# A change to a kernel

A Trainium2 kernel in raw Bass. Each change is traced through the code before it is run; then its result is given, and at the end why.

## The inputs

From the reference program:

~~~python
kernel_name = 'mk_cond_resid_d2_seqx_r2_25264b'
_drawn_inputs = setup_inputs
def setup_inputs(seed: int=0):
    np.random.seed(seed)
    _w = jnp.asarray
    def _rec_inputs():
        import jax
        import jax.numpy as jnp
        _rk = jax.random.key(seed)
        x = -7.109e-05 + 0.9999 * jax.random.normal(jax.random.fold_in(_rk, 1), (32, 512, 512), jnp.float32)
        _lenS = 512 - jax.random.randint(jax.random.fold_in(_rk, 7), (32,), 0, max(1, 512 // 4) + 1, jnp.int32)
        _lenS2 = 512 - jax.random.randint(jax.random.fold_in(_rk, 8), (32,), 0, max(1, 512 // 4) + 1, jnp.int32)
        itok_B_0_8 = jax.random.randint(jax.random.fold_in(_rk, 11), (32,), 0, 9, jnp.int32)
        itok_B_0_30 = jax.random.randint(jax.random.fold_in(_rk, 12), (32,), 0, 31, jnp.int32)
        return (x, itok_B_0_8, itok_B_0_30)
    x, itok_B_0_8, itok_B_0_30 = _rec_inputs()
    def _L0_cond_setup():
        import jax, jax.numpy as jnp
        import numpy as np
        LN_EPS = 1e-05
        key = jax.random.key(seed)
        ks = jax.random.split(key, 8)
        B, S, H, A, L = (32, 1024, 512, 128, 10)
        return {'hidden_states': jax.random.normal(ks[0], (B, S, H), dtype=jnp.float32), 'language_ids': jax.random.randint(ks[1], (B,), 0, L, dtype=jnp.int64), 'W1': jax.random.normal(ks[2], (L, H, A), dtype=jnp.float32) * (1.0 / np.sqrt(H)), 'b1': jnp.zeros((L, A), dtype=jnp.float32), 'W2': jax.random.normal(ks[3], (L, A, H), dtype=jnp.float32) * (1.0 / np.sqrt(A)), 'b2': jnp.zeros((L, H), dtype=jnp.float32), 'gamma': jnp.ones((L, H), dtype=jnp.float32), 'beta': jnp.zeros((L, H), dtype=jnp.float32)}
    _L0_cond_all = _L0_cond_setup()
    _L0_cond_in = {k: v for k, v in _L0_cond_all.items() if k in ('W1', 'b1', 'W2', 'b2', 'gamma', 'beta')}
    del _L0_cond_all
    def _L1_cond_setup():
        import jax, jax.numpy as jnp
        import numpy as np
        C, I, O = (32, 512, 512)
        B, T = (64, 256)
        key = jax.random.key(seed)
        kx, kc, kw, kb = jax.random.split(key, 4)
        x = jax.random.normal(kx, (B, T, I), dtype=jnp.float32)
        cat_ids = jax.random.randint(kc, (B,), 0, C)
        W = 0.02 * jax.random.normal(kw, (C, I, O), dtype=jnp.float32)
        b = jnp.zeros((C, O), dtype=jnp.float32)
        return {'x': x, 'cat_ids': cat_ids, 'W': W, 'b': b}
    _L1_cond_all = _L1_cond_setup()
    _L1_cond_in = {k: v for k, v in _L1_cond_all.items() if k in ('W', 'b')}
    del _L1_cond_all
    return {'x': x, 'itok_B_0_8': itok_B_0_8, 'itok_B_0_30': itok_B_0_30, 'L0_cond_W1': _L0_cond_in['W1'], 'L0_cond_b1': _L0_cond_in['b1'], 'L0_cond_W2': _L0_cond_in['W2'], 'L0_cond_b2': _L0_cond_in['b2'], 'L0_cond_gamma': _L0_cond_in['gamma'], 'L0_cond_beta': _L0_cond_in['beta'], 'L1_cond_W': _L1_cond_in['W'], 'L1_cond_b': _L1_cond_in['b']}
def setup_inputs(seed=0):
    import zlib
    import numpy as np
    out = dict(_drawn_inputs(seed))
    spreads = {'L0_cond_b1': (0.0, 0.1),
     'L0_cond_b2': (0.0, 0.1),
     'L0_cond_gamma': (1.0, 0.2),
     'L0_cond_beta': (0.0, 0.1),
     'L1_cond_b': (0.0, 0.1)}
    factors = {}
    for name, (base, spread) in spreads.items():
        noise = np.random.default_rng([zlib.crc32(name.encode()), seed]).standard_normal(out[name].shape)
        drawn = base * np.exp(spread * noise) if base else spread * noise
        out[name] = jnp.asarray(drawn.astype(out[name].dtype))
    for name, factor in factors.items():
        out[name] = (out[name] * factor).astype(out[name].dtype)
    return out
~~~

## The kernel

This version passes the check below. Parts that the changes do not touch are left out, as marked.

~~~python
import concourse.bass as bass
from concourse import mybir
from contextlib import ExitStack
ROUND = 6
class Step:
    def __init__(self, h, p):
        self.h, self.p = h, p
        self.b, self.x = p % 2, p % 3
    def sample(self, back):
        return ROUND * self.h + (self.p - back)
    def pairs(self, back):
        return ROUND // 2 * self.h + (self.p - back) // 2
    def count(self, per, back, more):
        return (ROUND * per) * self.h + (per * (self.p - back) + more)
    def since(self, k):
        return ROUND * self.h + self.p >= k if isinstance(self.h, int) else k <= 2 + ROUND
    def last(self, s):
        return isinstance(self.h, int) and ROUND * self.h + self.p == s
def adapter_then_conditional_linear(nc, x, lang_ids, cat_ids, W1, b1, W2, b2, gamma, beta, W, b, out):
    F32 = mybir.dt.float32
    F32R = mybir.dt.float32r
    I32 = mybir.dt.int32
    ALU = mybir.AluOpType
    ACT = mybir.ActivationFunctionType
    S, T, H = x.shape
    L, _, A = W1.shape
    G = W.shape[0]
    P = 128
    NT = T // P
    NC = H // P
    NP = 2 * NC + 1
    NS = 3
    EPS = 1e-5
    assert A == P and NT == 4 and NC == 4 and S % ROUND == 2 and S > 2 * ROUND
    NQ, SQ = 4, 32
    NB = T // SQ
# ... lines 37 to 41 left out
    def quad(n):
        return slice(n * SQ, (n + 1) * SQ)
    ctx = ExitStack()
    with ctx:
        def sb(name, shape, dt=F32):
            return ctx.enter_context(nc.sbuf_tensor(name, shape, dt))
        def bank(name):
            return ctx.enter_context(nc.psum_tensor(name, [P, 512], F32))
        def sem(name):
            return ctx.enter_context(nc.semaphore(name))
# ... lines 52 to 57 left out
        params = [sb(f"params{i}", [P, NP]) for i in range(2)]
        x_quad = [sb(f"x_quad{i}", [P, NB, NC * SQ]) for i in range(2)]
        xT = [sb(f"xT{i}", [P, NC, T]) for i in range(3)]
# ... lines 61 to 66 left out
        hT_hi = sb("hT_hi", [P, T], F32R)
        hT_lo = sb("hT_lo", [P, T], F32R)
# ... lines 69 to 74 left out
        rstd = sb("rstd", [P, NT])
        neg_mean_rstd = sb("neg_mean_rstd", [P, NT])
        norm = sb("norm", [P, NT, H])
        x1T_hi = [sb(f"x1T_hi{i}", [P, NC, T], F32R) for i in range(2)]
        x1T_lo = [sb(f"x1T_lo{i}", [P, NC, T], F32R) for i in range(2)]
        w_hi = [sb(f"w_hi{i}", [P, NC, H], F32R) for i in range(2)]
        w_lo = [sb(f"w_lo{i}", [P, NC, H], F32R) for i in range(2)]
# ... lines 82 to 87 left out
        param_rows = norm[0:L, :, :]
        param_table = sb("param_table", [P, L, NP])
        y_bank = [bank(f"y_bank{i}") for i in range(2)]
        n_bank = [bank(f"n_bank{i}") for i in range(2)]
        d_bank = [bank(f"d_bank{i}") for i in range(2)]
        o_bank = [bank(f"o_bank{i}") for i in range(2)]
        neg_mean_copy, var_eps, newton, newton2 = (d_bank[1][:, n * NT:(n + 1) * NT] for n in range(4))
        def first_xT_bank(c):
            return [*n_bank, *o_bank][c]
        def norm_bank(k, c):
            return y_bank[c - 2] if c >= 2 and not k.since(2) else n_bank[c % 2]
        def by_chunk(k):
            return k.since(3) and not k.last(S)
        def down_bank(t):
            return [d_bank[1], *y_bank, d_bank[0]][t]
        lang_in = sem("lang_in")
        cat_in = sem("cat_in")
        rows_in = sem("rows_in")
        first_x_in = [sem(f"first_x_in{t}") for t in range(NT - 1)]
        first_b1_in = sem("first_b1_in")
        xq_in = [sem(f"xq_in{i}") for i in range(2)]
        x_in = [sem(f"x_in{i}") for i in range(2)]
        w1_in = [sem(f"w1_in{i}") for i in range(2)]
        w2_in = [sem(f"w2_in{i}") for i in range(2)]
        b2_in = [sem(f"b2_in{i}") for i in range(2)]
        params_in = [sem(f"params_in{i}") for i in range(2)]
# ... lines 114 to 117 left out
        first_xT_turned = sem("first_xT_turned")
# ... lines 119 to 121 left out
        linear_done = sem("linear_done")
        w2_hi_done = sem("w2_hi_done")
        norm_done = sem("norm_done")
# ... lines 125 to 127 left out
        h_hi_done = sem("h_hi_done")
# ... lines 129 to 132 left out
        xT_done = sem("xT_done")
        x1_done = sem("x1_done")
        x1_lo_done = sem("x1_lo_done")
# ... lines 136 to 138 left out
        stat_done = sem("stat_done")
        rstd_only_done = sem("rstd_only_done")
        rstd_done = sem("rstd_done")
        out_done = sem("out_done")
        ident_done = sem("ident_done")
        w2_lo_done = sem("w2_lo_done")
        diag_done = sem("diag_done")
        x_b2_done = sem("x_b2_done")
        w_lo_done = sem("w_lo_done")
        w1_hi_done = sem("w1_hi_done")
        xs_hi_done = sem("xs_hi_done")
        w1_lo_done = sem("w1_lo_done")
        xs_lo_done = sem("xs_lo_done")
        OUT_CREDIT = 2
        STORE_CREDIT = 16
        block = ctx.enter_context(nc.Block())
        @block.sync
        def _(sp):
            def sample_id(which, s, count):
                return sp.value_load(ids[0:1, which, bass.ds(s, 1)], min_val=0, max_val=count - 1)
            def load_x_quads(s, p, quads=(0, 1)):
                for n in quads:
                    sp.dma_start(x_quad[p][quad(n), :, :],
                                 x_quads[bass.ds(s, 1), n].rearrange("o j b f -> j (o b) f")
                                 ).then_inc(xq_in[p], 16)
            def load_x(s, p):
                sp.dma_start(x_tok[p][:, :, :], x_rows[bass.ds(s, 1)].rearrange("o p t h -> p (o t) h")
                             ).then_inc(x_in[p], 16)
            def load_w1(lang, p):
                sp.dma_start(w1_raw[p][:, :, :], w1_rows[bass.ds(lang, 1)].rearrange("o p c a -> p (o c) a")
                             ).then_inc(w1_in[p], 16)
            def load_w2(lang, p):
                sp.dma_start(w2_raw[p][:, :], W2[bass.ds(lang, 1)].rearrange("o a h -> (o a) h")
                             ).then_inc(w2_in[p], 16)
            def load_b2(lang, p):
                sp.dma_start(b2_bc[p][:, :], b2[bass.ds(lang, 1)].to_broadcast([P, H])
                             ).then_inc(b2_in[p], 16)
            def load_params(lang, p):
                sp.dma_start(params[p][:, :], param_table[:, bass.ds(lang, 1), :].rearrange("p o n -> p (o n)")
                             ).then_inc(params_in[p], 16)
            def load_w(g, p):
                sp.dma_start(w_raw[p][:, :, :], w_rows[bass.ds(g, 1)].rearrange("o p c h -> p (o c) h")
                             ).then_inc(w_in[p], 16)
            def load_b(g, p):
                sp.dma_start(b_bc[p][:, :], b[bass.ds(g, 1)].to_broadcast([P, H])).then_inc(b_in[p], 16)
            def store(k, back, half, lo=0, hi=2):
                sp.wait_ge(out_done, k.count(NT, back, 2 * half + hi + OUT_CREDIT))
                dst = out_rows[bass.ds(k.sample(back), 1)].rearrange("o p t h -> p (o t) h")
                sp.dma_start(dst[:, 2 * half + lo:2 * half + hi, :], out_half[half][:, lo:hi, :]
                             ).then_inc(stored[half], 16)
            def step(h, p, quads=True, loads=True, w_load=True, turn=True, linear=True):
                k = Step(h, p)
                p, q = k.b, 1 - k.b
                if loads:
                    lang = sample_id(0, k.sample(-1), L)
                if w_load:
                    cat_w = sample_id(1, k.sample(0), G)
                if turn:
                    cat_b = sample_id(1, k.sample(1), G)
                if quads:
                    sp.wait_ge(xT_done, k.count(NC, 0, NC))
                    load_x_quads(k.sample(-2), p)
                if loads:
                    sp.wait_ge(sq_done, k.count(NT, 0, 0))
                    load_w1(lang, q)
                    load_w2(lang, q)
                if w_load:
                    if k.since(2):
                        sp.wait_ge(w_lo_done, k.count(NC, 1, 0))
                    load_w(cat_w, p)
                if loads:
                    load_b2(lang, q)
                    load_x(k.sample(-1), q)
                if turn:
                    if k.since(2):
                        sp.wait_ge(out_done, k.count(NT, 2, OUT_CREDIT))
                    load_b(cat_b, q)
                if linear:
                    store(k, 2, 0)
                if loads:
                    sp.wait_ge(x1_lo_done, k.count(NC, 0, 0))
                    load_params(lang, q)
                if linear:
                    store(k, 2, 1)
            sp.dma_start(ids[0:1, 0, :], lang_ids.rearrange("(o s) -> o s", o=1)).then_inc(lang_in, 16)
            sp.dma_start(x_tok[0][:, 0, :], x_rows[0, :, 0, :]).then_inc(first_x_in[0], 16)
            sp.dma_start(x_tok[0][:, 2, :], x_rows[0, :, 2, :]).then_inc(first_x_in[2], 16)
            sp.dma_start(ids[0:1, 1, :], cat_ids.rearrange("(o s) -> o s", o=1)).then_inc(cat_in, 16)
            sp.wait_ge(lang_in, 16)
            lang0 = sample_id(0, 0, L)
            load_w1(lang0, 0)
            load_b2(lang0, 0)
            load_w2(lang0, 0)
            sp.dma_start(params[0][:, 2 * NC:NP], b1[bass.ds(lang0, 1)].rearrange("o a -> a o")
                         ).then_inc(first_b1_in, 16)
            load_x(1, 1)
            lang1 = sample_id(0, 1, L)
            load_b2(lang1, 1)
            load_w1(lang1, 1)
            load_w2(lang1, 1)
            sp.wait_ge(cat_in, 16)
            load_w(sample_id(1, 0, G), 0)
            sp.wait_ge(table_done, 1)
            sp.dma_start(params[0][:, 0:2 * NC],
                         param_table[:, bass.ds(lang0, 1), 0:2 * NC].rearrange("p o n -> p (o n)")
                         ).then_inc(params_in[0], 16)
            load_params(lang1, 1)
            load_x_quads(2, 0, range(NQ))
            step(0, 1, linear=False)
            for p in range(2, 2 + ROUND):
                step(0, p)
            with sp.Fori(1, S // ROUND - 1) as h:
                for p in range(2, 2 + ROUND):
                    step(h, p)
# ... lines 253 to 258 left out
            store(last, 2, 1, 0, 1)
            store(last, 2, 1, 1, 2)
            sp.wait_ge(stored[0], 16 * S + STORE_CREDIT)
            sp.wait_ge(stored[1], 16 * (S + 1) + STORE_CREDIT)
        @block.gpsimd
        def _(pool):
            pool.memset(ident[:, :], 0.0).then_inc(ident_done, 1)
            pool.memset(eps[:, :], EPS).then_inc(ident_done, 1)
            pool.wait_ge(ident_done, 2)
            pool.affine_select(out=ident[:, :], in_=ident[:, :], compare_op=ALU.not_equal, fill=1.0,
                               base=0, pattern=[[-1, P]], channel_multiplier=1).then_inc(ident_done, 1)
            def low_w2(p, count):
                pool.wait_ge(w2_hi_done, count)
                pool.tensor_tensor(w2_lo[p][:, :], w2_raw[p][:, :], w2_hi[p][:, :].bitcast(F32),
                                   ALU.subtract).then_inc(w2_lo_done, 1)
            def low_w1(k):
                pool.wait_ge(w1_hi_done, k.count(1, 1, 0))
                pool.tensor_tensor(w1_lo[:, :, :], w1_raw[1 - k.b][:, 0:NS, :], w1_hi[:, :, :].bitcast(F32),
                                   ALU.subtract).then_inc(w1_lo_done, 1)
            def low_xs(k):
                pool.wait_ge(xs_hi_done, k.count(1, 1, 0))
                for c in range(NS):
                    pool.tensor_tensor(xs_lo[:, c, :], xT[(k.x + 1) % 3][:, c, :], xs_hi[:, c, :].bitcast(F32),
                                       ALU.subtract).then_inc(xs_lo_done, 1)
            def step(h, p, adapter=True, turn=True, follow=True):
                k = Step(h, p)
                p, q = k.b, 1 - k.b
                def plus_identity():
                    pool.wait_ge(w_in[q], 16 * k.pairs(1) + 16)
                    raw = w_raw[q][:, :, :]
                    blocks = bass.AP(raw.tensor, raw.offset, [[NC * H, P], [H + 1, NC], [NC, P]])
                    pool.tensor_tensor(blocks, blocks,
                                       ident[:, :].rearrange("p (o n) -> p o n", o=1).to_broadcast([P, NC, P]),
                                       ALU.add).then_inc(diag_done, 1)
                def plus_b2(t):
                    if t == 0:
                        pool.wait_ge(x_in[p], 16 * k.pairs(0) + 16)
                        pool.wait_ge(b2_in[p], 16 * k.pairs(0) + 16)
                        if not k.since(2):
                            pool.wait_ge(first_xT_turned, k.count(NC, 0, NC))
                    pool.tensor_tensor(x_tok[p][:, t, :], x_tok[p][:, t, :], b2_bc[p][:, :],
                                       ALU.add).then_inc(x_b2_done, 1)
                def low_w(c):
                    if c % 2 == 0:
                        pool.wait_ge(w_hi_done, k.count(2, 1, c // 2 + 1))
                    pool.tensor_tensor(w_lo[q][:, c, :], w_raw[q][:, c, :],
                                       w_hi[q][:, c, :].bitcast(F32), ALU.subtract).then_inc(w_lo_done, 1)
                if not k.since(2):
                    plus_b2(0)
                    plus_b2(1)
                    if turn:
                        low_w2(1, 2)
                    plus_b2(2)
                    plus_b2(3)
                    if turn:
                        plus_identity()
                        for c in range(NC):
                            low_w(c)
                else:
                    if turn:
                        plus_identity()
                    if adapter:
                        plus_b2(0)
                        plus_b2(1)
                    if turn:
                        low_w(0)
                        low_w(1)
                    if adapter:
                        plus_b2(2)
                        plus_b2(3)
                    if turn:
                        low_w(2)
                        low_w(3)
                if follow:
                    low_w2(q, k.count(1, -1, 1))
                    if k.since(2):
                        low_w1(k)
                        low_xs(k)
# ... lines 337 to 348 left out
        def _(act):
            def high_w2(p, pairs, k=None):
                act.wait_ge(w2_in[p], 16 * pairs + 16)
                if k is not None and k.since(1):
                    act.wait_ge(down_done, k.count(NT, 0, 0))
                act.activation(w2_hi[p][:, :], w2_raw[p][:, :], ACT.Copy).then_inc(w2_hi_done, 1)
            def high_w2_of_next(k):
                high_w2(1 - k.b, k.pairs(-1), k)
            def normalise(k, t):
                if t == 0:
                    act.wait_ge(rstd_done, k.count(1, 0, 0))
                    if k.since(2):
                        act.wait_ge(nT_done, k.count(NC, 1, 0))
                dst, src = norm[:, t, :], y[:, t, :]
                if by_chunk(k):
                    dst, src = (dst.rearrange("p (c f) -> p c f", c=NC), src.rearrange("p (f c) -> p c f", c=NC))
                act.activation(dst, src, ACT.Identity, scale=rstd[:, t:t + 1],
                               bias=neg_mean_rstd[:, t:t + 1]).then_inc(norm_done, 1)
            def high_w(k, c):
                q = 1 - k.b
                if c == 0:
                    if k.since(2):
                        act.wait_ge(out_done, k.count(NT, 2, OUT_CREDIT))
                    act.wait_ge(diag_done, k.count(1, 0, 0))
                act.activation(w_hi[q][:, c:c + 2, :], w_raw[q][:, c:c + 2, :], ACT.Copy).then_inc(w_hi_done, 1)
            def high_x1(k, c):
                q = 1 - k.b
                if c == 0:
                    act.wait_ge(params_in[q], 16 * k.pairs(1) + 16)
                act.wait_ge(x1_done, k.count(NC, 1, c + 1))
                act.activation(x1T_hi[q][:, c, :], norm_bank(k, c)[:, :], ACT.Identity,
                               bias=params[q][:, NC + c:NC + c + 1]).then_inc(x1_hi_done, 1)
            def relu(k):
                act.wait_ge(up_done, k.count(1, 0, 1))
                if k.since(1):
                    act.wait_ge(params_in[k.b], 16 * k.pairs(0) + 16)
                else:
                    act.wait_ge(first_b1_in, 16)
                act.activation(d_bank[0][:, :], d_bank[0][:, :], ACT.Relu,
                               bias=params[k.b][:, 2 * NC:NP]).then_inc(relu_done, 1)
                act.wait_ge(relu_done, k.count(1, 0, 1))
                act.activation(hT_hi[:, :], d_bank[0][:, :], ACT.Copy).then_inc(h_hi_done, 1)
            def square(k, t):
                act.wait_ge(y_done, k.count(NT, 0, t + 1))
                act.wait_ge(mean_done, k.count(NT, 0, t + 1))
                act.activation(x_tok[k.b][:, t, :], y[:, t, :], ACT.Square, bias=neg_mean[:, t:t + 1],
                               accum_out=sq_sum[:, t:t + 1]).then_inc(sq_done, 1)
            def deviation(k):
                act.wait_ge(sq_done, k.count(NT, 0, NT))
                act.activation(std[:, :], sq_sum[:, :], ACT.Sqrt, scale=1.0 / H,
                               bias=eps[:, 0:1]).then_inc(std_done, 1)
            def high_w1_of_next(k):
                act.wait_ge(w1_in[1 - k.b], 16 * k.pairs(-1) + 16)
                act.activation(w1_hi[:, :, :], w1_raw[1 - k.b][:, 0:NS, :], ACT.Copy).then_inc(w1_hi_done, 1)
            def high_xs_of_next(k):
                act.wait_ge(xT_done, k.count(NC, 0, NC + NS))
                act.activation(xs_hi[:, :, :], xT[(k.x + 1) % 3][:, 0:NS, :], ACT.Copy).then_inc(xs_hi_done, 1)
            def step(h, p, adapter=True, follow=True):
                k = Step(h, p)
                if k.last(2):
                    for t in range(NT):
                        normalise(k, t)
                    high_w(k, 0)
                else:
                    high_w(k, 0)
                    for t in range(NT):
                        normalise(k, t)
                high_w(k, 2)
                if adapter:
                    relu(k)
                if follow and not k.last(S - 2):
                    load_next_x_quads(k)
                high_x1(k, 0)
                high_x1(k, 1)
                if follow:
                    high_w2_of_next(k)
                    high_w1_of_next(k)
                    high_xs_of_next(k)
                if adapter:
                    square(k, 0)
                    square(k, 1)
                    square(k, 2)
                high_x1(k, 2)
                high_x1(k, 3)
                if adapter:
                    square(k, 3)
                    deviation(k)
            def load_x_quads(s, p):
                for n in (2, 3):
                    act.dma_start(x_quad[p][quad(n), :, :],
                                  x_quads[bass.ds(s, 1), n].rearrange("o j b f -> j (o b) f")
                                  ).then_inc(xq_in[p], 16)
            def load_next_x_quads(k):
                act.wait_ge(xT_done, k.count(NC, 0, NC))
                load_x_quads(k.sample(-2), k.b)
            act.dma_start(x_tok[0][:, 1, :], x_rows[0, :, 1, :]).then_inc(first_x_in[1], 16)
            act.dma_start(x_tok[0][:, 3, :], x_rows[0, :, 3, :]).then_inc(x_in[0], 16)
            act.dma_start(param_rows[:, 0, :], gamma).then_inc(rows_in, 16)
            act.dma_start(param_rows[:, 1, :], beta).then_inc(rows_in, 16)
            act.dma_start(param_rows[:, 2, 0:A], b1).then_inc(rows_in, 16)
            act.wait_ge(ident_done, 2)
            act.activation(spare[:, 3:4], eps[:, 0:1], ACT.Sqrt)
            k0, k1 = Step(0, 0), Step(0, 1)
            def copy_first_xT(p, c):
                act.wait_ge(first_xT_turned, NC * p + c + 1)
                act.activation(xT[p][:, c, :], first_xT_bank(c)[:, :], ACT.Copy).then_inc(xT_done, 1)
            for c in range(NC):
                copy_first_xT(0, c)
            high_w2(0, 0)
            relu(k0)
            copy_first_xT(1, 0)
            copy_first_xT(1, 1)
            high_w2_of_next(k0)
            for t in range(NT):
                square(k0, t)
            deviation(k0)
            relu(k1)
            for t in range(NT - 1):
                normalise(k1, t)
            high_w(k1, 0)
            high_w(k1, 2)
            square(k1, 0)
            square(k1, 1)
            high_x1(k1, 0)
# ... lines 473 to 489 left out
        def _(dve):
            STATS = 5
            dve.memset(zeros[:, :], 0.0).then_inc(zeros_done, 1)
            dve.memset(spare[:, 0:1], 0.0).then_inc(out_done, OUT_CREDIT)
            for half in range(2):
                dve.memset(spare[:, 1 + half:2 + half], 0.0).then_inc(stored[half], STORE_CREDIT)
            def copy_table():
                dve.wait_ge(table_turned, 1)
                dve.tensor_copy(param_table[:, :, :], d_bank[1][:, 0:NP * L].rearrange("p (n l) -> p l n", l=L)
                                ).then_inc(table_done, 1)
            def turn_next_x(k, c):
                if c == 0:
                    dve.wait_ge(xq_in[1 - k.b], 16 * NQ * k.pairs(-1))
                dve.transpose(xT[(k.x + 1) % 3][:, c, :].rearrange("p (b j) -> p b j", j=SQ),
                              x_quad[1 - k.b][:, :, c::NC]).then_inc(xT_done, 1)
            def low_h(k):
                dve.wait_ge(h_hi_done, k.count(1, 0, 1))
                dve.tensor_tensor(hT_lo[:, :], d_bank[0][:, :], hT_hi[:, :].bitcast(F32),
                                  ALU.subtract).then_inc(h_lo_done, 1)
            def y_tile(k, t):
                dve.wait_ge(down_done, k.count(NT, 0, t + 1))
                dve.wait_ge(x_b2_done, k.count(NT, 0, t + 1))
                if k.since(1) and not k.since(2):
                    dve.wait_ge(norm_done, NT)
                dve.scalar_tensor_tensor(y[:, t, :], down_bank(t)[:, :], 1.0, x_tok[k.b][:, t, :],
                                         ALU.mult, ALU.add, accum_out=y_sum[:, t:t + 1]
                                         ).then_inc(y_done, 1)
            def mean(k, t):
                dve.wait_ge(y_done, k.count(NT, 0, t + 1))
                dve.tensor_scalar(neg_mean[:, t:t + 1], y_sum[:, t:t + 1], -1.0 / H, None, ALU.mult
                                  ).then_inc(mean_done, 1)
            def y_pair(k, i):
                if i == 0 and k.since(2):
                    dve.wait_ge(norm_done, k.count(NT, 0, 0))
                y_tile(k, 2 * i)
                y_tile(k, 2 * i + 1)
                mean(k, 2 * i)
                mean(k, 2 * i + 1)
            def variance(k):
                dve.tensor_scalar(neg_mean_copy, y_sum[:, :], -1.0 / H, None, ALU.mult).then_inc(stat_done, 1)
                dve.wait_ge(sq_done, k.count(NT, 0, NT))
                dve.tensor_scalar(var_eps, sq_sum[:, :], 1.0 / H, EPS, ALU.mult, ALU.add).then_inc(stat_done, 1)
            def inverse_deviation(k):
                dve.wait_ge(std_done, k.count(1, 0, 1))
                dve.reciprocal(r0[:, :], std[:, :]).then_inc(stat_done, 1)
                dve.wait_ge(stat_done, k.count(STATS, 0, 3))
                dve.scalar_tensor_tensor(newton, r0[:, :], -0.5, var_eps, ALU.mult, ALU.mult).then_inc(stat_done, 1)
                dve.wait_ge(stat_done, k.count(STATS, 0, 4))
                dve.tensor_tensor(newton2, newton, r0[:, :], ALU.mult).then_inc(stat_done, 1)
                dve.wait_ge(stat_done, k.count(STATS, 0, 5))
                dve.scalar_tensor_tensor(rstd[:, :], newton2, 1.5, r0[:, :], ALU.add, ALU.mult
                                         ).then_inc(rstd_only_done, 1)
                dve.wait_ge(rstd_only_done, k.count(1, 0, 1))
                dve.tensor_tensor(neg_mean_rstd[:, :], neg_mean_copy, rstd[:, :], ALU.mult
                                         ).then_inc(rstd_done, 1)
            def x1(k, c):
                q = 1 - k.b
                if c == 0:
                    dve.wait_ge(params_in[q], 16 * k.pairs(1) + 16)
                dve.wait_ge(nT_done, k.count(NC, 1, c + 1))
                dve.scalar_tensor_tensor(norm_bank(k, c)[:, :], norm_bank(k, c)[:, :], params[q][:, c:c + 1],
                                         xT[(k.x + 2) % 3][:, c, :], ALU.mult, ALU.add).then_inc(x1_done, 1)
            def low_x1(k, c):
                q = 1 - k.b
                dve.wait_ge(x1_hi_done, k.count(NC, 1, c + 1))
                dve.scalar_tensor_tensor(x1T_lo[q][:, c, :], norm_bank(k, c)[:, :],
                                         params[q][:, NC + c:NC + c + 1], x1T_hi[q][:, c, :].bitcast(F32),
                                         ALU.add, ALU.subtract).then_inc(x1_lo_done, 1)
            def output(k, t):
                dve.wait_ge(linear_done, k.count(NT, 2, t + 1))
                if t == 0:
                    dve.wait_ge(b_in[k.b], 16 * k.pairs(2) + 16)
                if t % 2 == 0:
                    dve.wait_ge(stored[t // 2], k.count(16, 2, STORE_CREDIT))
                dve.tensor_tensor(out_half[t // 2][:, t % 2, :], o_bank[t % 2][:, :], b_bc[k.b][:, :],
                                  ALU.add).then_inc(out_done, 1)
            def step(h, p, adapter=True, follow=True):
                k = Step(h, p)
                if follow:
                    turn_next_x(k, 0)
                    turn_next_x(k, 1)
                output(k, 0)
                if follow:
                    turn_next_x(k, 2)
                    turn_next_x(k, 3)
                output(k, 1)
                x1(k, 0)
                if adapter:
                    low_h(k)
                x1(k, 1)
                low_x1(k, 0)
                low_x1(k, 1)
                output(k, 2)
                if adapter:
                    y_pair(k, 0)
                    y_pair(k, 1)
                x1(k, 2)
                x1(k, 3)
                low_x1(k, 2)
                low_x1(k, 3)
                output(k, 3)
                if adapter:
                    variance(k)
                    inverse_deviation(k)
            k0, k1 = Step(0, 0), Step(0, 1)
            dve.wait_ge(w2_hi_done, 1)
            dve.tensor_tensor(w2_lo[0][:, :], w2_raw[0][:, :], w2_hi[0][:, :].bitcast(F32), ALU.subtract
                              ).then_inc(w2_lo_done, 1)
            copy_table()
            low_h(k0)
            for t in range(NT):
                y_tile(k0, t)
                mean(k0, t)
            dve.wait_ge(xT_done, NC + 2)
            for c in (2, 3):
                dve.wait_ge(first_xT_turned, NC + c + 1)
                dve.tensor_copy(xT[1][:, c, :], first_xT_bank(c)[:, :]).then_inc(xT_done, 1)
            variance(k0)
            inverse_deviation(k0)
            dve.wait_ge(rstd_done, 1)
            for t in (3,):
                dve.tensor_scalar(norm[:, t, :], y[:, t, :], rstd[:, t:t + 1], neg_mean_rstd[:, t:t + 1],
                                  ALU.mult, ALU.add).then_inc(norm_done, 1)
            low_h(k1)
            y_pair(k1, 0)
            y_pair(k1, 1)
            x1(k1, 0)
            x1(k1, 1)
            low_x1(k1, 0)
            low_x1(k1, 1)
            x1(k1, 2)
            x1(k1, 3)
            low_x1(k1, 2)
            low_x1(k1, 3)
            variance(k1)
            inverse_deviation(k1)
            turn_next_x(k1, 0)
            turn_next_x(k1, 1)
            turn_next_x(k1, 2)
            turn_next_x(k1, 3)
            for p in range(2, 2 + ROUND):
                step(0, p)
            with dve.Fori(1, S // ROUND - 1) as h:
                for p in range(2, 2 + ROUND):
# ... lines 634 to 640 left out
        def _(pe):
            def split_product(acc, lhs_hi, lhs_lo, rhs_hi, rhs_lo, first, last):
                pe.matmul(acc, lhs_hi, rhs_hi, start=first, stop=False)
                pe.matmul(acc, lhs_hi, rhs_lo, start=False, stop=False)
                return pe.matmul(acc, lhs_lo, rhs_hi, start=False, stop=last)
            def keep_clock(count, idle_bank=n_bank[1]):
                for _ in range(count):
                    pe.matmul(idle_bank[:, 0:P], zeros[:, :], zeros[:, :], start=True, stop=True)
            def turn_norm(k, c):
                if c == 0:
                    pe.wait_ge(norm_done, k.count(NT, 0, 0))
                if k.since(2):
                    pe.wait_ge(x1_lo_done, k.count(NC, 1, c - 1))
                elif c >= 2:
                    pe.wait_ge(y_done, NT + c)
                for t in range(NT):
                    ins = pe.transpose(norm_bank(k, c)[:, t * P:(t + 1) * P],
                                       norm[:, t, c * P:(c + 1) * P] if by_chunk(k) else norm[:, t, c::NC],
                                       ident[:, :])
                ins.then_inc(nT_done, 1)
            def up(k):
                acc, parts = d_bank[0][:, :], NS if k.since(3) else 0
                pe.wait_ge(w1_in[k.b], 16 * k.pairs(0) + 16)
                if k.since(1):
                    pe.wait_ge(y_done, k.count(NT, 0, 0))
                for c in range(parts, NC):
                    pe.wait_ge(xT_done, k.count(NC, 0, c + 1))
                    ins = pe.matmul(acc, w1_raw[k.b][:, c, :], xT[k.x][:, c, :], start=c == parts, stop=c == NC - 1 and not parts)
                if parts:
                    pe.wait_ge(w1_lo_done, k.count(1, 2, 0))
                for c in range(parts):
                    pe.wait_ge(xs_lo_done, k.count(NS, 3, c + 1))
                    ins = split_product(acc, w1_hi[:, c, :], w1_lo[:, c, :], xs_hi[:, c, :], xs_lo[:, c, :],
                                        False, c == parts - 1)
                ins.then_inc(up_done, 1)
            def down(k):
                pe.wait_ge(h_lo_done, k.count(1, 0, 1))
                pe.wait_ge(w2_lo_done, k.count(1, 0, 1))
                for t in range(NT):
                    tokens = slice(t * P, (t + 1) * P)
                    split_product(down_bank(t)[:, :], hT_hi[:, tokens], hT_lo[:, tokens],
                                  w2_hi[k.b][:, :], w2_lo[k.b][:, :], True, True).then_inc(down_done, 1)
            def linear_tile(k, t):
                p = k.b
                pe.wait_ge(out_done, k.count(NT, 2, t - 1 + OUT_CREDIT))
                tokens = slice(t * P, (t + 1) * P)
                for c in range(NC):
                    if t == 0:
                        pe.wait_ge(w_lo_done, k.count(NC, 2, c + 1))
                        pe.wait_ge(x1_lo_done, k.count(NC, 2, c + 1))
                    ins = split_product(o_bank[t % 2][:, :], x1T_hi[p][:, c, tokens], x1T_lo[p][:, c, tokens],
                                        w_hi[p][:, c, :], w_lo[p][:, c, :], c == 0, c == NC - 1)
                ins.then_inc(linear_done, 1)
            def step(h, p):
                k = Step(h, p)
                linear_tile(k, 0)
                linear_tile(k, 1)
                up(k)
                turn_norm(k, 0)
                turn_norm(k, 1)
                linear_tile(k, 2)
                down(k)
                turn_norm(k, 2)
                turn_norm(k, 3)
                linear_tile(k, 3)
            k0, k1 = Step(0, 0), Step(0, 1)
            def turn_first_x():
                for t in range(NT):
                    pe.wait_ge(first_x_in[t] if t < NT - 1 else x_in[0], 16)
                    for c in range(NC):
                        ins = pe.transpose(first_xT_bank(c)[:, t * P:(t + 1) * P], x_tok[0][:, t, c::NC], ident[:, :])
                        if t == NT - 1:
                            ins.then_inc(first_xT_turned, 1)
                    if t < NT - 1:
                        keep_clock(2, y_bank[1])
            def turn_second_x(c):
                if c == 0:
                    pe.wait_ge(x_in[1], 16)
                pe.wait_ge(xT_done, c + 1)
                for t in range(NT):
                    ins = pe.transpose(first_xT_bank(c)[:, t * P:(t + 1) * P], x_tok[1][:, t, c::NC], ident[:, :])
                ins.then_inc(first_xT_turned, 1)
            pe.wait_ge(zeros_done, 1)
            keep_clock(8, y_bank[1])
            pe.wait_ge(ident_done, 3)
            turn_first_x()
            up(k0)
            pe.wait_ge(rows_in, 48)
            for n in range(NP):
                rows = param_rows[:, n // NC, n % NC::NC] if n < 2 * NC else param_rows[:, 2, 0:A]
                ins = pe.transpose(d_bank[1][:, n * L:(n + 1) * L], rows, ident[0:L, 0:L])
            ins.then_inc(table_turned, 1)
            turn_second_x(0)
            turn_second_x(1)
            pe.wait_ge(table_done, 1)
            down(k0)
            turn_second_x(2)
            turn_second_x(3)
            up(k1)
            keep_clock(4, o_bank[1])
            down(k1)
            for c in range(NC):
                turn_norm(k1, c)
            keep_clock(12, o_bank[1])
            for p in range(2, 2 + ROUND):
                step(0, p)
            with pe.Fori(1, S // ROUND) as h:
                for p in range(2, 2 + ROUND):
                    step(h, p)
            k = Step(S // ROUND, 2)
# ... lines 751 to 760 left out
_INS = ["x", "itok_B_0_8", "itok_B_0_30", "L0_cond_W1", "L0_cond_b1", "L0_cond_W2", "L0_cond_b2",
        "L0_cond_gamma", "L0_cond_beta", "L1_cond_W", "L1_cond_b"]
def kernel(**inputs):
# ... lines 764 to 769 left out
    for name in _INS:
        a = _np.ascontiguousarray(inputs[name])
        arrays[f"in_{name}"] = a
        args.append(nc.dram_tensor(f"in_{name}", a.shape, _mybir.dt.from_np(a.dtype), kind="ExternalInput").ap())
    shape = inputs["x"].shape
    args.append(nc.dram_tensor("out", shape, _mybir.dt.float32, kind="ExternalOutput").ap())
# ... lines 776 to 779 left out
~~~

## The check

Each version is built for the chip and then run in the instruction-level simulator with its race detector on. The run must end, and the outputs must be finite and agree with the reference within bounds. A version can fail by a data race, a semaphore race, a deadlock, NaN or inf, wrong values, a read of memory that it has not written, or a refusal by the build. The simulator fills memory that was never written with NaN and refuses most reads of bytes that still belong to an earlier tile.

## Change 1, to the kernel above

~~~diff
--- before.py
+++ after.py
@@ -98,13 +98,15 @@
             return y_bank[c - 2] if c >= 2 and not k.since(2) else n_bank[c % 2]
         def by_chunk(k):
             return k.since(3) and not k.last(S)
+        def up_bank(k):
+            return n_bank[1] if k.since(1) and not k.since(2) else d_bank[0]
         def down_bank(t):
             return [d_bank[1], *y_bank, d_bank[0]][t]
         lang_in = sem("lang_in")
         cat_in = sem("cat_in")
         rows_in = sem("rows_in")
         first_x_in = [sem(f"first_x_in{t}") for t in range(NT - 1)]
-        first_b1_in = sem("first_b1_in")
+        first_b1_in = [sem(f"first_b1_in{i}") for i in range(2)]
         xq_in = [sem(f"xq_in{i}") for i in range(2)]
         x_in = [sem(f"x_in{i}") for i in range(2)]
         w1_in = [sem(f"w1_in{i}") for i in range(2)]
@@ -230,7 +232,7 @@
             load_b2(lang0, 0)
             load_w2(lang0, 0)
             sp.dma_start(params[0][:, 2 * NC:NP], b1[bass.ds(lang0, 1)].rearrange("o a -> a o")
-                         ).then_inc(first_b1_in, 16)
+                         ).then_inc(first_b1_in[0], 16)
             load_x(1, 1)
             lang1 = sample_id(0, 1, L)
             load_b2(lang1, 1)
@@ -238,12 +240,14 @@
             load_w2(lang1, 1)
             sp.wait_ge(cat_in, 16)
             load_w(sample_id(1, 0, G), 0)
+            sp.dma_start(params[1][:, 2 * NC:NP], b1[bass.ds(lang1, 1)].rearrange("o a -> a o")
+                         ).then_inc(first_b1_in[1], 16)
+            load_x_quads(2, 0, range(NQ))
             sp.wait_ge(table_done, 1)
-            sp.dma_start(params[0][:, 0:2 * NC],
-                         param_table[:, bass.ds(lang0, 1), 0:2 * NC].rearrange("p o n -> p (o n)")
-                         ).then_inc(params_in[0], 16)
-            load_params(lang1, 1)
-            load_x_quads(2, 0, range(NQ))
+            for lang, p in ((lang0, 0), (lang1, 1)):
+                sp.dma_start(params[p][:, 0:2 * NC],
+                             param_table[:, bass.ds(lang, 1), 0:2 * NC].rearrange("p o n -> p (o n)")
+                             ).then_inc(params_in[p], 16)
             step(0, 1, linear=False)
             for p in range(2, 2 + ROUND):
                 step(0, p)
@@ -262,6 +266,9 @@
             sp.wait_ge(stored[1], 16 * (S + 1) + STORE_CREDIT)
         @block.gpsimd
         def _(pool):
+            pool.dma_start(param_rows[:, 0, :], gamma).then_inc(rows_in, 16)
+            pool.dma_start(param_rows[:, 1, :], beta).then_inc(rows_in, 16)
+            pool.dma_start(param_rows[:, 2, 0:A], b1).then_inc(rows_in, 16)
             pool.memset(ident[:, :], 0.0).then_inc(ident_done, 1)
             pool.memset(eps[:, :], EPS).then_inc(ident_done, 1)
             pool.wait_ge(ident_done, 2)
@@ -380,14 +387,14 @@
                                bias=params[q][:, NC + c:NC + c + 1]).then_inc(x1_hi_done, 1)
             def relu(k):
                 act.wait_ge(up_done, k.count(1, 0, 1))
-                if k.since(1):
+                if k.since(2):
                     act.wait_ge(params_in[k.b], 16 * k.pairs(0) + 16)
                 else:
-                    act.wait_ge(first_b1_in, 16)
-                act.activation(d_bank[0][:, :], d_bank[0][:, :], ACT.Relu,
+                    act.wait_ge(first_b1_in[k.b], 16)
+                act.activation(up_bank(k)[:, :], up_bank(k)[:, :], ACT.Relu,
                                bias=params[k.b][:, 2 * NC:NP]).then_inc(relu_done, 1)
                 act.wait_ge(relu_done, k.count(1, 0, 1))
-                act.activation(hT_hi[:, :], d_bank[0][:, :], ACT.Copy).then_inc(h_hi_done, 1)
+                act.activation(hT_hi[:, :], up_bank(k)[:, :], ACT.Copy).then_inc(h_hi_done, 1)
             def square(k, t):
                 act.wait_ge(y_done, k.count(NT, 0, t + 1))
                 act.wait_ge(mean_done, k.count(NT, 0, t + 1))
@@ -443,9 +450,6 @@
                 load_x_quads(k.sample(-2), k.b)
             act.dma_start(x_tok[0][:, 1, :], x_rows[0, :, 1, :]).then_inc(first_x_in[1], 16)
             act.dma_start(x_tok[0][:, 3, :], x_rows[0, :, 3, :]).then_inc(x_in[0], 16)
-            act.dma_start(param_rows[:, 0, :], gamma).then_inc(rows_in, 16)
-            act.dma_start(param_rows[:, 1, :], beta).then_inc(rows_in, 16)
-            act.dma_start(param_rows[:, 2, 0:A], b1).then_inc(rows_in, 16)
             act.wait_ge(ident_done, 2)
             act.activation(spare[:, 3:4], eps[:, 0:1], ACT.Sqrt)
             k0, k1 = Step(0, 0), Step(0, 1)
@@ -456,14 +460,15 @@
                 copy_first_xT(0, c)
             high_w2(0, 0)
             relu(k0)
-            copy_first_xT(1, 0)
-            copy_first_xT(1, 1)
-            high_w2_of_next(k0)
+            for c in range(NC):
+                copy_first_xT(1, c)
+            high_w2(1, 0)
             for t in range(NT):
                 square(k0, t)
             deviation(k0)
+            normalise(k1, 0)
             relu(k1)
-            for t in range(NT - 1):
+            for t in range(1, NT):
                 normalise(k1, t)
             high_w(k1, 0)
             high_w(k1, 2)
@@ -504,13 +509,13 @@
                               x_quad[1 - k.b][:, :, c::NC]).then_inc(xT_done, 1)
             def low_h(k):
                 dve.wait_ge(h_hi_done, k.count(1, 0, 1))
-                dve.tensor_tensor(hT_lo[:, :], d_bank[0][:, :], hT_hi[:, :].bitcast(F32),
+                dve.tensor_tensor(hT_lo[:, :], up_bank(k)[:, :], hT_hi[:, :].bitcast(F32),
                                   ALU.subtract).then_inc(h_lo_done, 1)
             def y_tile(k, t):
                 dve.wait_ge(down_done, k.count(NT, 0, t + 1))
                 dve.wait_ge(x_b2_done, k.count(NT, 0, t + 1))
                 if k.since(1) and not k.since(2):
-                    dve.wait_ge(norm_done, NT)
+                    dve.wait_ge(norm_done, t + 1)
                 dve.scalar_tensor_tensor(y[:, t, :], down_bank(t)[:, :], 1.0, x_tok[k.b][:, t, :],
                                          ALU.mult, ALU.add, accum_out=y_sum[:, t:t + 1]
                                          ).then_inc(y_done, 1)
@@ -592,24 +597,18 @@
                     variance(k)
                     inverse_deviation(k)
             k0, k1 = Step(0, 0), Step(0, 1)
+            copy_table()
             dve.wait_ge(w2_hi_done, 1)
             dve.tensor_tensor(w2_lo[0][:, :], w2_raw[0][:, :], w2_hi[0][:, :].bitcast(F32), ALU.subtract
                               ).then_inc(w2_lo_done, 1)
-            copy_table()
             low_h(k0)
             for t in range(NT):
                 y_tile(k0, t)
                 mean(k0, t)
-            dve.wait_ge(xT_done, NC + 2)
-            for c in (2, 3):
-                dve.wait_ge(first_xT_turned, NC + c + 1)
-                dve.tensor_copy(xT[1][:, c, :], first_xT_bank(c)[:, :]).then_inc(xT_done, 1)
             variance(k0)
             inverse_deviation(k0)
-            dve.wait_ge(rstd_done, 1)
-            for t in (3,):
-                dve.tensor_scalar(norm[:, t, :], y[:, t, :], rstd[:, t:t + 1], neg_mean_rstd[:, t:t + 1],
-                                  ALU.mult, ALU.add).then_inc(norm_done, 1)
+            turn_next_x(k1, 0)
+            turn_next_x(k1, 1)
             low_h(k1)
             y_pair(k1, 0)
             y_pair(k1, 1)
@@ -623,8 +622,6 @@
             low_x1(k1, 3)
             variance(k1)
             inverse_deviation(k1)
-            turn_next_x(k1, 0)
-            turn_next_x(k1, 1)
             turn_next_x(k1, 2)
             turn_next_x(k1, 3)
             for p in range(2, 2 + ROUND):
@@ -659,9 +656,9 @@
                                        ident[:, :])
                 ins.then_inc(nT_done, 1)
             def up(k):
-                acc, parts = d_bank[0][:, :], NS if k.since(3) else 0
+                acc, parts = up_bank(k)[:, :], NS if k.since(3) else 0
                 pe.wait_ge(w1_in[k.b], 16 * k.pairs(0) + 16)
-                if k.since(1):
+                if k.since(2):
                     pe.wait_ge(y_done, k.count(NT, 0, 0))
                 for c in range(parts, NC):
                     pe.wait_ge(xT_done, k.count(NC, 0, c + 1))
@@ -691,10 +688,25 @@
                     ins = split_product(o_bank[t % 2][:, :], x1T_hi[p][:, c, tokens], x1T_lo[p][:, c, tokens],
                                         w_hi[p][:, c, :], w_lo[p][:, c, :], c == 0, c == NC - 1)
                 ins.then_inc(linear_done, 1)
+            def first_linear_pair(k):
+                for t in range(2):
+                    pe.wait_ge(out_done, k.count(NT, 2, t - 1 + OUT_CREDIT))
+                for c in range(NC):
+                    pe.wait_ge(w_lo_done, k.count(NC, 2, c + 1))
+                    pe.wait_ge(x1_lo_done, k.count(NC, 2, c + 1))
+                    for t in range(2):
+                        tokens = slice(t * P, (t + 1) * P)
+                        ins = split_product(o_bank[t][:, :], x1T_hi[k.b][:, c, tokens], x1T_lo[k.b][:, c, tokens],
+                                            w_hi[k.b][:, c, :], w_lo[k.b][:, c, :], c == 0, c == NC - 1)
+                        if c == NC - 1:
+                            ins.then_inc(linear_done, 1)
             def step(h, p):
                 k = Step(h, p)
-                linear_tile(k, 0)
-                linear_tile(k, 1)
+                if k.last(2):
+                    first_linear_pair(k)
+                else:
+                    linear_tile(k, 0)
+                    linear_tile(k, 1)
                 up(k)
                 turn_norm(k, 0)
                 turn_norm(k, 1)
@@ -711,8 +723,6 @@
                         ins = pe.transpose(first_xT_bank(c)[:, t * P:(t + 1) * P], x_tok[0][:, t, c::NC], ident[:, :])
                         if t == NT - 1:
                             ins.then_inc(first_xT_turned, 1)
-                    if t < NT - 1:
-                        keep_clock(2, y_bank[1])
             def turn_second_x(c):
                 if c == 0:
                     pe.wait_ge(x_in[1], 16)
@@ -721,27 +731,25 @@
                     ins = pe.transpose(first_xT_bank(c)[:, t * P:(t + 1) * P], x_tok[1][:, t, c::NC], ident[:, :])
                 ins.then_inc(first_xT_turned, 1)
             pe.wait_ge(zeros_done, 1)
-            keep_clock(8, y_bank[1])
+            keep_clock(6, y_bank[1])
             pe.wait_ge(ident_done, 3)
             turn_first_x()
-            up(k0)
             pe.wait_ge(rows_in, 48)
             for n in range(NP):
                 rows = param_rows[:, n // NC, n % NC::NC] if n < 2 * NC else param_rows[:, 2, 0:A]
                 ins = pe.transpose(d_bank[1][:, n * L:(n + 1) * L], rows, ident[0:L, 0:L])
             ins.then_inc(table_turned, 1)
-            turn_second_x(0)
-            turn_second_x(1)
+            up(k0)
+            for c in range(NC):
+                turn_second_x(c)
             pe.wait_ge(table_done, 1)
             down(k0)
-            turn_second_x(2)
-            turn_second_x(3)
             up(k1)
             keep_clock(4, o_bank[1])
             down(k1)
             for c in range(NC):
                 turn_norm(k1, c)
-            keep_clock(12, o_bank[1])
+            keep_clock(8, o_bank[1])
             for p in range(2, 2 + ROUND):
                 step(0, p)
             with pe.Fori(1, S // ROUND) as h:
~~~

### Trace

1. Hunks in order.
 - New `up_bank(k)`: step 1 accumulates `up` in `n_bank[1]`, every other step in `d_bank[0]`. `first_b1_in` becomes two semaphores.
 - sp prologue: b1 of sample 0 signals `first_b1_in[0]`; a new DMA puts b1 of lang1 in `params[1][:, 8:9]`; `load_x_quads(2, 0, range(NQ))` moves before the `table_done` wait; two param loads of columns 0:8 replace one such load plus `load_params(lang1, 1)`.
 - gamma, beta and b1 rows move from the act queue to the pool queue.
 - `relu`, `low_h`, `up` use `up_bank`; `relu` takes `first_b1_in[k.b]` for steps 0 and 1; `up` drops the `y_done` wait at step 1.
 - act prologue: copies all four xT[1] chunks, `high_w2(1, 0)` without the `down_done` wait, `normalise(k1, 0)` before `relu(k1)`, `normalise` does t=3 too.
 - dve prologue: `copy_table` first; chunk copies and the norm t=3 op go; `turn_next_x(k1, 0/1)` earlier; `y_tile` waits `norm_done >= t + 1`.
 - pe: `first_linear_pair` for step 2, table transposes before `up(k0)`, four `turn_second_x` before `down(k0)`, fewer `keep_clock` calls.

2. `params` b1 column. Sample 0: partition 0..127, column 8, semaphore [0]. Sample 1: [1]. `relu(k0)` has k.b = 0, `relu(k1)` k.b = 1, each wait 16 with one increment of 16. From step 2, `params_in[0]` must reach 16*pairs(0)+16; pairs(0) at p=2, h=0 is 3*0 + 2//2 = 1, so 32: the prologue load plus `load_params` in step(0,1). At p=3, 3//2 = 1, 32 on `params_in[1]`: prologue plus step 2's load. Counts hold. `load_params` in step 1 writes `params[0]` after `x1_lo_done` >= count(NC,0,0) = 4. `low_x1(k1, 3)` makes 4, after every read of `params[0]` by x1 and high_x1, and relu(k0) came earlier. Sound.

3. `x1(k1, 0)` waits `params_in[0]` >= 16*pairs(1)+16 = 16*0+16 = 16. Columns 0:8 are what x1 and high_x1 read. For x1(k2), q=1, pairs(1)=(2-1)//2=0, 16 on `params_in[1]`: columns 0:8 loaded. Good. The b1 DMA and the param DMA write different columns of one tile.

4. `load_x_quads(2, 0, range(NQ))` early: writes `x_quad[0]`, never used before, on `xq_in[0]`, 64. `turn_next_x(k1, 0)` waits `xq_in[0]` >= 16*4*pairs(-1) = 64*((1+1)//2) = 64. Good. It writes `xT[(1+1)%3] = xT[2]`, unused before. Was the wait before it needed? No reader of either buffer precedes.

5. Does `turn_next_x(k1)` early upset `xT_done` counts? Increments: act copies xT[0] four, xT[1] four (act), then dve turns 4. Dve's turn 0 and 1 now come before `low_h(k1)`. Could they come before act's copies of xT[1]? Dve program order: copy_table, low_h(k0), y_tile(k0) with `down_done`. `down(k0)` on pe follows `turn_second_x(3)` in order, but does not wait for act's copies of xT[1]. Then `variance(k0)` waits `sq_done` >= 4: act's `square(k0, t)` follow the copies in act's FIFO, and `sq_done` increments come at completion in order after the copies. So the dve's turns come after `xT_done` = 8. A wait `xT_done >= 5..8` in `up(k1)` can only be met by act's copies. In the step-1 sp `step(0,1)`: `quads=True`, wait `xT_done` >= count(4,0,4) = 8, then `load_x_quads(k.sample(-2)=3, p=1)` writes `x_quad[1]`, fresh; count 8 is met at copies done. Fine. That races nothing: `turn_next_x(k1)` reads `x_quad[0]`.
 `turn_second_x(c)` waits `xT_done` >= c+1, up to 4, before overwriting the first bank chunk: met by act's own in-order copies.

6. Banks: `first_xT_bank` = n0, n1, o0, o1. `up(k1)` writes `n_bank[1]`, which held chunk 1 of x1. Its readers: act `copy_first_xT(1, 1)`, `xT_done` 6. `up(k1)` loops c 0..3: before c=0 waits `xT_done` >= count(4,0,1) = 4+1 = 5. That covers `copy_first_xT(1, 0)` from `n_bank[0]` only. The first matmul into `n_bank[1]` with start then may run while act reads `n_bank[1]` in `copy_first_xT(1, 1)`. Question: does any other wait cover it? pe order: `turn_second_x(0..3)`, `wait table_done 1`, `down(k0)`, then `up(k1)`. `down(k0)` waits `h_lo_done` >= 1 (relu(k0), before the copies) and `w2_lo_done` >= 1 (dve's first). Neither depends on act's `copy_first_xT(1, 1)`. `up(k1)` also waits `w1_in[1]` >= 16, a DMA. The dropped `y_done` wait at step 1 was count(4,0,0)=4, and y_done does not depend on the copies either. So the order of act's read of `n_bank[1]` against pe's c=0 write is not enforced: `xT_done` >= 5 proves only the copy of chunk 0.

7. Check of that: act's order is relu(k0), Copy to hT_hi (`h_hi_done`), `copy_first_xT(1, 0)`, `(1, 1)`... Pe after turn_second_x runs `down(k0)` with twelve matmuls, so in time the copies are probably over long before; yet `down(k0)` waits on low_h(k0), which starts at `h_hi_done`, concurrently with act's copies. The matmul of 512 columns float32r, 4*3 of them, follows. `xT_done` at 5 would have been met, likely 6 too. Copy (1,1) starts right after copy (1,0) as `first_xT_turned` >= 6 is already met, unless x_in[1] is late; but pe's down(k0) is after all turn_second_x, so turned = 8 by then. Act then needs about four copies, roughly 4*0.6 µs; low_h plus down take about 0.7 + several µs. No timing collision seems likely, but a race detector that goes by semaphores sees no ordering edge between copy (1,1) and the c=0 matmul.

8. Is there a transitive edge via act's `high_w2(1, 0)`? That raises `w2_hi_done` = 2, pool's `low_w2(1, 2)` gives `w2_lo_done` 2, which `down(k1)` awaits, after `up(k1)`. Too late. Via `xT_done`: 5 is reached on completion of copy (1,0); the sixth is a separate increment. `plus_b2` on pool: waits `first_xT_turned`, pe-produced. `turn_second_x(1)` writes n_bank[1] after `xT_done` >= 2, the copy from sample 0. In `keep_clock` nothing. So no edge; the PE write and the ScalarE read touch the same bank with no order.
 Does fp32 matmul start at c=0? `parts` = 0 for k1 since since(3) is false, `range(0, 4)`, `start=c == parts`. Yes the first matmul at c=0 overwrites the whole `n_bank[1]` after only `xT_done` >= 5.

9. Also `d_bank[1]` for the table and `down(k0)`: pe waits `table_done` before, good. Table transposes before `up(k0)` use `norm[0:L]` rows: `rows_in` 48 from pool DMAs, fine. `normalise(k1, 0)` writes `norm` after `rstd_done` >= 1, downstream of the table. Deadlock check: dve `copy_table` precedes w2_lo; `table_turned` needs only rows and ident. Fine.

10. `y_tile(k1, t)` overwrites `y[:, t]` after `norm_done` >= t+1, act in order: sound. `square(k1)` overwrites x_tok. `high_w2(1, 0)` has pairs 0, waits `w2_in[1]` 16, writes fresh `w2_hi[1]`; fine. `turn_norm(k1, 1)` writes `n_bank[1]` after `norm_done` >= 4; its readers are relu(k1)/low_h(k1). `low_h(k1)` precedes `down(k1)` by `h_lo_done`, so closed. `up(k1)` no longer touches `d_bank[0]`. `down(k1)` writes `d_bank[1]`, where `variance(k0)` keeps `neg_mean_copy` and `var_eps`; down(k1) waits `h_lo_done` >= 2, `low_h(k1)` after `inverse_deviation(k0)` on dve, in order. For y_bank, down(k1) t=1 after low_h(k1), which follows y_tile(k0). Closed. `down(k1)` t=3 writes `d_bank[0]`, read by y_tile(k0): same edge.

11. `first_linear_pair` at `k.last(2)`, h=0 int: `out_done` waits 1 and 2 at count 0 + (-1+2)=1, 2: met by the memset's credit of 2. Banks o0, o1 interleave in separate banks, so each `start` clears its own bank. `linear_done` counts 1 and 2. `w_lo_done` and `x1_lo_done` c+1 on one owner each. Sound. keep_clock on o_bank[1] needs act's copy of chunk 3: `up(k1)` has waited `xT_done` 8 before it. Closed.

12. Weighing: values are probably unaffected in time, but step 6 leaves a ScalarE read and a TensorE write of `n_bank[1]` ordered by no semaphore, which the race detector would report. The forecast is a data race between `copy_first_xT(1, 1)` and the first matmul of `up(k1)`; no earlier fault was found. The doubt is whether the detector, following the actual run, takes a later observed order as enough.

Verdict before the run: it fails with a data race (chance of passing: 20 in 100).

### Result

The version failed with a data race.

~~~text
PsumBankConflict: PSUM bank conflict (core 0): PE WRITE(n_bank1) and the earlier Activation READ(n_bank1) both use PSUM bank 3, partitions 0-31, and nothing orders them: the earlier instruction is Activation instruction #12 and engine PE is only synchronized with Activation instructions through #11.
Prior Instruction I-2148 : ACT Activation wait:S[first_xT_turned]>=6 out=[dt.float32@xT1_set+512:[[2048, 128], [1, 512]]] in=[dt.float32@n_bank1_set:[[512, 128], [1, 512]], 0, 1, 0] func=ActivationFunctionType.Copy  update:S[xT_done]++1
Current Instruction I-4902 :  PE Matmult wait:S[xT_done]>=5 out=[dt.float32@n_bank1_set:[[512, 128], [1, 512]]] in=[dt.float32@xT1_set:[[2048, 128], [1, 512]], dt.float32@w1_raw1_set:[[512, 128], [1, 128]]] start_tensor_calc=True stop_tensor_calc=False tile_size=(128, 128) tile_position=(0, 0) 
~~~

## Trying a fix

Step 6 found it: PE's I-4902 waits `xT_done` >= 5, but `copy_first_xT(1, 1)` (I-2148) reading `n_bank1` supplies 6. With every `turn_second_x` before `down(k0)`, pool's `low_w2(1, 2)` may also raise `w2_lo_done` before dve does.

~~~diff
--- before.py
+++ after.py
@@ -315,4 +315,5 @@
                     plus_b2(1)
                     if turn:
+                        pool.wait_ge(w2_lo_done, 1)
                         low_w2(1, 2)
                     plus_b2(2)
@@ -745,4 +746,5 @@
             pe.wait_ge(table_done, 1)
             down(k0)
+            pe.wait_ge(xT_done, NC + 2)
             up(k1)
             keep_clock(4, o_bank[1])
~~~

PE now sees the sixth copy complete before `up(k1)` clears `n_bank[1]`. Pool's `w2_lo_done` increment now follows dve's. Neither wait closes a cycle: act's copies need only transposes already issued, and dve's first subtract needs the rows pool issued first and act's `high_w2(0, 0)`. No count changes. The doubt is another prologue ordering lost in the moves, perhaps in left-out lines. Chance of passing: 82 in 100.

The patched version passed the check.

The run confirms that with both waits no race is reported; neither hunk ran alone, so the `w2_lo_done` one is not proven, and the patched version was not run on a chip. The patch cures the fault. The wait for 6 is the least that covers the bank's reader. It gives up the overlap of Pool's `low_w2(1, 2)` with DVE's first `w2_lo` subtraction. The printed code shows no further place to mend. The try says that act's copies need only transposes already issued. They also stand behind `high_w2(0, 0)` and `relu(k0)` in act's queue, which need the w2 and b1 loads and `up(k0)`. DVE's first subtraction also needs `table_turned`, which PE raises after `turn_first_x()`. None of these waits on the two new waits, so there is still no cycle. The Pool hunk also rests on left-out lines: Pool's calls of `step` for steps 0 and 1 are not printed.

## Why change 1 failed

Deciding rule: one engine's write to a PSUM bank must be ordered by a semaphore after another engine's read of the same bank and quadrant. The Trainium skill's PSUM page says that TensorE writing and ScalarE reading the same bank and quadrant at once raises `PSUM_COLLISION` and returns wrong data. A chip is therefore exposed whenever the two overlap (not run).

In the kernel before the change the same wait was harmless, because step 1 accumulated in `d_bank[0]`, which no `copy_first_xT` reads.

For `w2_lo_done` the rule is that an increment which a wait does not count is safe when it is ordered after the wait or after the increments that the wait counted. Before the change `turn_second_x(2)` and `turn_second_x(3)` came after `down(k0)`, and `plus_b2` of step 1 waits `first_xT_turned` >= 8, so Pool's increment came after PE's wait. The patched version puts it after DVE's increment.

The trace in hindsight. The forecast was right. Step 6 decided it; step 8 searched for another edge.
Step 1's "without the `down_done` wait" is true of the new call but names no change: `k0.since(1)` is False, so `high_w2_of_next(k0)` never had that wait.
Step 6, "(dve's first)": once every `turn_second_x` precedes `down(k0)`, no printed line orders Pool's `low_w2(1, 2)` after DVE's increment, so either can be the one that brings `w2_lo_done` to 1. The data of `w2_lo[0]` and DVE's increment are covered all the same, because `down(k0)` first waits `h_lo_done` >= 1 and `low_h(k0)` follows DVE's subtraction in its queue. The patched version orders the two with a Pool wait for `w2_lo_done` >= 1. Step 9, "`table_turned` needs only rows and ident": PE first runs `turn_first_x()`, so it also needs the `first_x_in` loads and `x_in[0]`.
The message settles step 12's doubt: the detector required a semaphore edge.

To carry over. When a change moves an accumulation into another PSUM bank, recount the wait before its first `start` matmul against the last reader of that bank, since a count that covers the operand chunk may stop one short of the copy that empties the bank. When it moves work ahead of a wait on a semaphore that two engines raise, check that the second engine's increment is still ordered after the wait or after the first's.
